# A change to a kernel

A Trainium2 kernel in raw Bass. Each change is traced through the code before it is run; then its result is given, and at the end why.

## The inputs

From the reference program:

~~~python
kernel_name = 'mk_gps_d4_gnn_r16_392c74'
~~~

The reference program's inputs, by name, type and shape:

~~~text
x: float32 [625, 512]
src: int32 [20625]
dst: int32 [20625]
edge_attr_32: float32 [20625, 32]
edge_attr_64: float32 [20625, 64]
edge_type_6: int32 [20625]
node_vec1: float32 [625, 1]
L0_gnn_Wq: float32 [512, 512]
L0_gnn_Wk: float32 [512, 512]
L0_gnn_Wv: float32 [512, 512]
L0_gnn_Wo: float32 [512, 512]
L0_gnn_ln1_g: float32 [512]
L0_gnn_ln1_b: float32 [512]
L0_gnn_ln2_g: float32 [512]
L0_gnn_ln2_b: float32 [512]
L0_gnn_W1: float32 [512, 128]
L0_gnn_b1: float32 [128]
L0_gnn_W2: float32 [128, 512]
L0_gnn_b2: float32 [512]
L0_mix_Wq: float32 [512, 512]
L0_mix_bq: float32 [512]
L0_mix_Wk: float32 [512, 512]
L0_mix_bk: float32 [512]
L0_mix_Wv: float32 [512, 512]
L0_mix_bv: float32 [512]
L0_mix_Wp: float32 [512, 512]
L0_mix_bp: float32 [512]
L0_mix_gamma_q: float32 [1]
L0_mix_beta_q: float32 [1]
L0_mix_gamma_k: float32 [1]
L0_mix_beta_k: float32 [1]
L0_mix_qG1: float32 [64, 64]
L0_mix_qG2: float32 [64, 64]
L0_mix_kG1: float32 [64, 64]
L0_mix_kG2: float32 [64, 64]
L0_ffn_Wg: float32 [512, 8]
L0_ffn_bg: float32 [8]
L0_ffn_W1: float32 [8, 512, 512]
L0_ffn_b1: float32 [8, 512]
L0_ffn_W2: float32 [8, 512, 512]
L0_ffn_b2: float32 [8, 512]
L1_gnn_f_w1: float32 [64, 16]
L1_gnn_f_b1: float32 [16]
L1_gnn_f_w2: float32 [16, 16]
L1_gnn_f_b2: float32 [16]
L1_gnn_s1_w: float32 [4, 16, 512]
L1_gnn_s1_b: float32 [4, 512]
L1_gnn_b1_w: float32 [4, 16, 512]
L1_gnn_b1_b: float32 [4, 512]
L1_gnn_wq: float32 [4, 512, 512]
L1_gnn_bq: float32 [4, 512]
L1_gnn_wk: float32 [4, 512, 512]
L1_gnn_bk: float32 [4, 512]
L1_gnn_wv: float32 [4, 512, 512]
L1_gnn_bv: float32 [4, 512]
L1_gnn_wo: float32 [4, 512, 512]
L1_gnn_bo: float32 [4, 512]
L1_gnn_s2_w: float32 [4, 16, 512]
L1_gnn_s2_b: float32 [4, 512]
L1_gnn_b2_w: float32 [4, 16, 512]
L1_gnn_b2_b: float32 [4, 512]
L1_gnn_m_w1: float32 [4, 512, 512]
L1_gnn_m_b1: float32 [4, 512]
L1_gnn_m_w2: float32 [4, 512, 512]
L1_gnn_m_b2: float32 [4, 512]
L1_mix_qkv_w: float32 [1536, 512]
L1_mix_qkv_b: float32 [1536]
L1_mix_out_w: float32 [512, 512]
L1_mix_out_b: float32 [512]
L1_mix_ln_gamma: float32 [512]
L1_mix_ln_beta: float32 [512]
L1_ffn_gate_w: float32 [8, 512]
L1_ffn_w1: float32 [8, 1024, 512]
L1_ffn_w2: float32 [8, 512, 1024]
L1_ffn_sg_gate: float32 [1024, 512]
L1_ffn_sg_up: float32 [1024, 512]
L1_ffn_sg_down: float32 [512, 1024]
L2_gnn_W_edge: float32 [96, 512]
L2_gnn_b_edge: float32 [512]
L2_gnn_W1: float32 [512, 512]
L2_gnn_b1: float32 [512]
L2_gnn_W2: float32 [512, 512]
L2_gnn_b2: float32 [512]
L2_mix_w_qkv: float32 [1536, 512]
L2_mix_w_proj: float32 [512, 512]
L2_mix_b_proj: float32 [512]
L2_ffn_w_gate: float32 [1408, 512]
L2_ffn_w_up: float32 [1408, 512]
L2_ffn_w_down: float32 [512, 1408]
L3_gnn_W_lower: float32 [512, 128]
L3_gnn_b_lower: float32 [128]
L3_gnn_W1: float32 [6, 128, 128]
L3_gnn_b1: float32 [128]
L3_gnn_W2: float32 [6, 128, 128]
L3_gnn_b2: float32 [128]
L3_gnn_W3: float32 [6, 128, 128]
L3_gnn_b3: float32 [128]
L3_gnn_W_upper: float32 [128, 512]
L3_gnn_b_upper: float32 [512]
L3_gnn_W_skip: float32 [512, 512]
L3_gnn_b_skip: float32 [512]
L3_mix_W_qkv: float32 [1536, 512]
L3_mix_W_out: float32 [512, 512]
L3_mix_b_out: float32 [512]
L3_ffn_pos_w: float32 [512, 1, 3]
L3_ffn_pos_b: float32 [512]
L3_ffn_qkv_w: float32 [1536, 512]
L3_ffn_qkv_b: float32 [1536]
L3_ffn_wo_w: float32 [512, 512]
L3_ffn_wo_b: float32 [512]
~~~

## The kernel

This version passes the check below. Parts that the changes do not touch are left out, as marked.

~~~python
from contextlib import ExitStack, contextmanager
import numpy as np
import concourse.bass as bass
from concourse import mybir
ALU = mybir.AluOpType
ACT = mybir.ActivationFunctionType
AX = mybir.AxisListType
F32 = mybir.dt.float32
F16 = mybir.dt.float16
BF16 = mybir.dt.bfloat16
I32 = mybir.dt.int32
U32 = mybir.dt.uint32
N = 625
D = 512
R = 125
NT = N // R
KB = D // 128
NP = N + 1
HALF = NP // 2
E = 20625
NCH = E // R
CPI = 5
FPI = 15
EF = 97
NREL = 6
WD = 32
NW = -(-N // WD)
WC = NREL * WD
WS = NT * WC
GC = 3
NG = NCH // GC
GW = 5
FAR = 64
TB = 2560
VS = 520
UC = 2048
RING = 8
NEXP = 8
H1B = 8
SUMS = 35
FB = 11
NBLK = 4
MASKED = -1.0e30
LEAST = -3.0e38
LN_EPS = 1.0e-5
TAU = 2 * np.pi
TAU_A = 6.28125
TAU_B = float(np.float32(TAU - TAU_A).view(np.int32) // 4096 * 4096 and
              (np.float32(TAU - TAU_A).view(np.int32) // 4096 * 4096).astype(np.int32).view(np.float32))
TAU_C = float(TAU - TAU_A - TAU_B)
ROUND = 1.5 * 2 ** 23
RINGS = {f"unit_full{s}": 16 for s in range(RING)} | {f"unit_free{s}": 1 for s in range(RING)}
def each(name, per, count):
    return {f"{name}{i}": per for i in range(count)}
# ... lines 55 to 61 stand in the diff
    "expert1": {k: 2 * v for k, v in RINGS.items()} | each("filled", 16, 2) | each("drained", 16, 2)
               | each("bank_filled", 5, 4) | each("bank_drained", 5, 4),
    "block": RINGS | each("filled", 31, 2) | each("drained", 31, 2)
             | each("bank_filled", 9, 4) | each("bank_drained", 9, 4)
             | dict(arrived=24, dve_step=40, pool_step=2, var_ready=2, rstd_ready=2,
                    max_ready=20, exp_done=20),
}
class Counts:
    def __init__(self):
        self.k, self.loops, self.slot, self.bank, self.unit = {}, [], 0, 0, 0
    def at(self, sem, k):
        for reg, per in self.loops:
            if per.get(sem.name, 0):
                k = reg * per[sem.name] + k
        return k
    def now(self, sem):
        return self.at(sem, self.k.get(sem.name, 0))
    def next(self, sem, by=1):
        self.k[sem.name] = self.k.get(sem.name, 0) + by
        return self.now(sem)
@contextmanager
def repeat(eng, c, name, times):
    with eng.Fori(0, times) as i:
        began = dict(c.k)
        c.loops.append((i, LOOPS[name]))
        yield i
        for sem, k in list(c.k.items()):
            by = k - began.get(sem, 0)
            if by:
                assert LOOPS[name].get(sem) == by, (name, sem, by, LOOPS[name].get(sem))
                c.k[sem] = k + (times - 1) * by
        c.loops.pop()
def gps_network(nc, t, out, n_units, stop=None):
    rel_dram = nc.dram_tensor("relation_counts", (NW, R, WS), F32, kind="Internal").ap()
    with ExitStack() as ctx:
        def sb(name, cols, dt=F32):
            return ctx.enter_context(nc.sbuf_tensor(name, [128, cols], dt))
        def sem(name):
            return ctx.enter_context(nc.semaphore(name))
        ring = sb("ring", RING * UC)
        X, XN, G, XT = sb("X", TB), sb("XN", TB), sb("G", TB), sb("XT", TB)
        arena = sb("arena", 4 * TB + NT * VS)
# ... lines 104 to 117 left out
        mx, nm = sb("mx", 4), sb("nm", 4)
        Z, rz = sb("Z", 16), sb("rz", 16)
        top, topi, topf = sb("top", 8 * NT), sb("topi", 8 * NT, U32), sb("topf", 8 * NT)
        wts, comb = sb("wts", 4 * NT), sb("comb", 8 * NT)
        kept = sb("kept", 600)
        emb, cond = sb("emb", NP), sb("cond", NP)
        def rows(buf, cols=D):
            return buf[:, 0:NT * cols].rearrange("p (r d) -> p r d", r=NT)
        def trans(buf, blocks=KB):
            return buf[:, 0:blocks * NP].rearrange("p (k n) -> p k n", k=blocks)
        Q0, K0, V0, A0, Y0 = (arena[:, a:b] for a, b in
                              ((0, TB), (TB, 2 * TB), (2 * TB, 2 * TB + NT * VS),
                               (2 * TB + NT * VS, 3 * TB + NT * VS), (3 * TB + NT * VS, 4 * TB + NT * VS)))
        Xr, XNr, Gr, XTt = rows(X), rows(XN), rows(G), trans(XT)
        QT, KT, YT, Ar = trans(Q0), trans(K0), trans(Y0), rows(A0)
        Kr, V = rows(K0), V0.rearrange("p (r d) -> p r d", r=NT)
        HT = arena[:, 0:FB * NP].rearrange("p (k n) -> p k n", k=FB)
        REL = arena[:, 0:NT * 768].rearrange("p (r d) -> p r d", r=NT)
        TOTW = arena[:, 0:NT * NW * WD].rearrange("p (r n) -> p r n", r=NT)
        TOT = TOTW[:, :, 0:NP]
        CNT = arena[:, NT * NW * WD:NT * NW * WD + NT * NP].rearrange("p (r n) -> p r n", r=NT)
        onehots = arena[:, 2 * NT * NW * WD:2 * NT * NW * WD + NT * NP]
        OH = onehots[:, 0:GC * NP // 2].bitcast(BF16).rearrange("p (b n) -> p b n", b=GC)
        OK = onehots[:, GC * NP // 2:GC * (NP + WC) // 2].bitcast(BF16).rearrange("p (b n) -> p b n", b=GC)
        OHF = onehots[:, 0:CPI * NP // 2].bitcast(BF16).rearrange("p (b n) -> p b n", b=CPI)
        at = 2 * NT * NW * WD + CPI * NP // 2
        parts = arena[:, at:at + (3 * CPI * 3 * EF + 1) // 2 + 1].bitcast(BF16)[:, 0:3 * CPI * 3 * EF]
        FP = parts.rearrange("p (b j a e) -> p b j a e", b=3, j=CPI, a=3)
# ... lines 146 to 151 stand in the diff
        stage = biases[:, 0:2 * WS].rearrange("p (b q t d) -> p b q t d", b=2, q=NT, t=NREL)
        B0 = biases[:, 0:NT * NP].rearrange("p (r n) -> p r n", r=NT)
        B1 = biases[:, NT * NP:2 * NT * NP].rearrange("p (r n) -> p r n", r=NT)
        loads = [arena[:, NT * 768:NT * 768 + GW * WS], biases[:, 0:GW * WS]]
        CR = [l.rearrange("p (w q t d) -> p w q t d", w=GW, q=NT, t=NREL) for l in loads]
        Pv = P[:, :].rearrange("p (b n) -> p b n", b=2)
        TMP = Pv
        P3 = biases[:, 0:3 * NP].rearrange("p (b n) -> p b n", b=3)
        left = G[:, 0:3 * NP].rearrange("p (b n) -> p b n", b=3)
        PTv = PT[:, :].rearrange("p (b j n) -> p b j n", b=2, j=NT)
        KVv = KV[:, :].rearrange("p (j d) -> p j d", j=4)
        PS = ctx.enter_context(nc.psum_tensor("PS", [128, 8, 512], F32))
        consts_landed = sem("consts_landed")
        unit_full = [sem(f"unit_full{s}") for s in range(RING)]
        unit_free = [sem(f"unit_free{s}") for s in range(RING)]
        filled = [sem(f"filled{s}") for s in range(2)]
        drained = [sem(f"drained{s}") for s in range(2)]
        bank_filled = [sem(f"bank_filled{s}") for s in range(4)]
        bank_drained = [sem(f"bank_drained{s}") for s in range(4)]
        arrived = sem("arrived")
        dve_step, act_step, pool_step = sem("dve_step"), sem("act_step"), sem("pool_step")
        var_ready, rstd_ready, rows_ready = sem("var_ready"), sem("rstd_ready"), sem("rows_ready")
        max_ready, exp_done, masked = sem("max_ready"), sem("exp_done"), sem("masked")
        spans_ready, spans_turned = sem("spans_ready"), sem("spans_turned")
        key_ready = sem("key_ready")
        onehot_ready = sem("onehot_ready")
        onehot_used = [sem(f"onehot_used{j}") for j in range(GC)]
        window_filled = [sem(f"window_filled{b}") for b in range(2)]
        window_read = [sem(f"window_read{b}") for b in range(2)]
# ... lines 181 to 187 stand in the diff
        elu_neg, elu_exp = sem("elu_neg"), sem("elu_exp")
        z_ready = sem("z_ready")
        abs_ready, scaled, quantised = sem("abs_ready"), sem("scaled"), sem("quantised")
        rel_landed = [sem("rel_landed0"), sem("rel_landed1")]
        passed = sem("passed")
        out_stored = sem("out_stored")
        CONSTS = 16 * 7
        def anchor(e):
            e.sem_inc(passed, 1)
        def meet(e, c):
            if c.loops:
                anchor(e)
            e.drain().then_inc(arrived, 1)
            e.wait_ge(arrived, c.next(arrived, 4))
            anchor(e)
        def slot_ap(s, p=128):
            return PS[0:p, 2 * s:2 * s + 2, 0:HALF]
        def scores_ap(s):
            return PS[0:R, 2 * s:2 * s + 2, :].rearrange("p b n -> p (b n)")[:, 0:N]
        def take_slot(pe, c):
            s = c.slot % 2
            c.slot += 1
            pe.wait_ge(drained[s], c.now(filled[s]))
            c.next(filled[s])
            c.next(drained[s])
            return s
        def take_bank(pe, c):
            b = c.bank % 4
            c.bank += 1
            pe.wait_ge(bank_drained[b], c.now(bank_filled[b]))
# ... lines 218 to 253 left out
        def release(e, s):
            e.sem_inc(unit_free[s], 1)
# ... lines 256 to 282 left out
        def pe_attend(pe, c, heads, dh, chosen):
# ... lines 284 to 293 left out
            def turn(i):
# ... lines 295 to 300 left out
                return b, c.now(filled[b])
# ... lines 302 to 322 left out
        def pe_attend_top(pe, c, heads, dh):
            for what, i in top_order(NT * heads):
# ... lines 325 to 341 left out
                pe.wait_ge(drained[b], c.now(filled[b]))
# ... lines 343 to 347 left out
        def pe_linear_attend(pe, c, krows):
# ... lines 349 to 354 left out
            for b in range(4):
                pe.wait_ge(bank_drained[b], c.now(bank_drained[b]))
# ... lines 357 to 362 left out
        def act_drain_T(act, c, dst, func, outs, bias=None, scale=None, freed=None, func_per=None):
            for o in range(outs):
                s = await_slot(act, c)
                if freed is not None and o == outs - 1:
                    release(act, freed)
                more = {}
                if bias is not None:
                    more["bias"] = bias(o)
                if scale is not None:
# ... lines 372 to 375 left out
        def act_drain_transposed(act, c, dst, bias=None):
            for r in range(NT):
                b = await_bank(act, c)
                src = PS[:, 4 + b, 0:KB * R].rearrange("p (k n) -> p k n", k=KB)
                if bias is None:
                    act.activation(dst[:, :, r * R:(r + 1) * R], src, ACT.Copy).then_inc(bank_drained[b], 1)
                else:
                    for k in range(KB):
                        ins = act.activation(dst[:, k, r * R:(r + 1) * R], src[:, k, :], ACT.Identity, bias=bias(k))
                    ins.then_inc(bank_drained[b], 1)
        def act_attend(act, c, heads, summed):
            total = NT * heads
            def exps(i):
# ... lines 389 to 391 left out
                more = dict(accum_out=Z[0:R, r % 2 * 8 + h:r % 2 * 8 + h + 1]) if summed else {}
# ... lines 393 to 398 left out
            for i in range(total):
                s = await_slot(act, c)
                act.activation(PTv[0:R, i % 2, 0:3, :], PS[0:R, 2 * s, 0:3 * R].rearrange("p (j n) -> p j n", j=3),
                               ACT.Copy)
                act.activation(PTv[0:R, i % 2, 3:5, :], PS[0:R, 2 * s + 1, 0:2 * R].rearrange("p (j n) -> p j n", j=2),
                               ACT.Copy).then_inc(drained[s], 1)
# ... lines 405 to 407 left out
        def act_attend_top(act, c, heads, scale):
# ... lines 409 to 414 left out
            for what, i in top_order(NT * heads):
# ... lines 416 to 423 left out
                act.activation(PTv[0:R, i % 2, 0:3, :], PS[0:R, 2 * s, 0:3 * R].rearrange("p (j n) -> p j n", j=3),
                               ACT.Copy)
                act.activation(PTv[0:R, i % 2, 3:5, :], PS[0:R, 2 * s + 1, 0:2 * R].rearrange("p (j n) -> p j n", j=2),
                               ACT.Copy).then_inc(drained[s], 1)
                if ahead:
                    exps()
        def act_linear_attend(act, c, scale):
            for j in range(4):
                b = await_bank(act, c)
                act.activation(KVv[0:64, j, 0:65], PS[0:64, 4 + b, 0:65], ACT.Copy, scale=scale)
                act.activation(KVv[64:128, j, 65:130], PS[64:128, 4 + b, 65:130], ACT.Copy,
                               scale=scale).then_inc(bank_drained[b], 1)
            pass_slots(c, NT)
        def dve_norm(v, c, src, dst, gain=None, shift=None, cond=False, signal=None, stats=True):
# ... lines 438 to 440 left out
            v.wait_ge(dve_step, c.now(dve_step))
            anchor(v)
            for r in range(NT):
                ins = v.bn_aggr(mv[0:R, 2 * r:2 * r + 2], st[0:R, 6 * r:6 * r + 6])
            ins.then_inc(var_ready, 1)
            c.next(var_ready)
            v.wait_ge(rstd_ready, c.next(rstd_ready))
            for r in range(NT):
                ins = v.tensor_scalar(dst[0:R, r, :], src[0:R, r, :], mv[0:R, 2 * r:2 * r + 1], rs[0:R, r:r + 1],
                                      ALU.subtract, ALU.mult)
                if gain is None and not cond:
                    ins.then_inc(rows_ready, 1)
                    k = c.next(rows_ready)
                else:
                    ins.then_inc(dve_step, 1)
                    k = c.next(dve_step)
            if gain is not None:
# ... lines 458 to 475 left out
        def pool_rstd(g, c):
            g.wait_ge(var_ready, c.next(var_ready))
            anchor(g)
            g.tensor_scalar(rs[0:R, :], mv[0:R, :].rearrange("p (r a) -> p r a", a=2)[:, :, 1], LN_EPS, None,
                            ALU.add).then_inc(pool_step, 1)
            g.wait_ge(pool_step, c.next(pool_step))
# ... lines 482 to 486 left out
        def dve_drain_rows(v, c, dst, row=None, freed=()):
            for r in range(NT):
# ... lines 489 to 493 left out
                if row is None:
                    ins = v.tensor_copy(dst(r), p)
                else:
                    ins = v.tensor_tensor(dst(r), p, row(r), ALU.add)
                ins.then_inc(bank_drained[b], 1)
        def tile_of(buf):
            return lambda r: buf[0:R, r, :]
        def await_own_banks(e, c):
            for b in range(4):
                e.wait_ge(bank_drained[b], c.now(bank_drained[b]))
        def await_own_slots(e, c):
            for s in range(2):
                e.wait_ge(drained[s], c.now(drained[s]))
        def dve_values(v, c, freed, bias=None):
            for r in range(NT):
# ... lines 509 to 513 left out
                if bias is None:
                    ins = v.tensor_copy(dst, src)
                else:
                    ins = v.tensor_tensor(dst, src, bias.rearrange("p (h d) -> p h d", d=64), ALU.add)
                ins.then_inc(bank_drained[b], 1)
        def dve_accumulate(v, c, dst, freed, row=None, stats=False):
# ... lines 520 to 523 left out
            for r in range(NT + 1):
# ... lines 525 to 531 left out
                if r > 0:
                    v.wait_ge(*written)
                    anchor(v)
                    v.bn_stats(st[0:R, 6 * (r - 1):6 * r], dst[0:R, r - 1, :]).then_inc(dve_step, 1)
                    c.next(dve_step)
                if r < NT:
                    written = bank_drained[b], c.now(bank_drained[b])
        def dve_attend(v, c, heads, dh, bias, scale):
            total = NT * heads
            def score(i):
                r, h = divmod(i, heads)
                s = await_slot(v, c)
                anchor(v)
# ... lines 545 to 547 left out
                v.wait_ge(drained[s], c.now(drained[s]))
# ... lines 549 to 573 left out
        def dve_linear_attend(v, c, guard):
            pass_banks(c, 4)
            for r in range(NT):
# ... lines 577 to 579 left out
                if guard is not None:
# ... lines 581 to 585 left out
                    v.wait_ge(dve_step, c.now(dve_step))
                    v.reciprocal(rz[0:R, z0:z0 + 8], rz[0:R, z0:z0 + 8]).then_inc(dve_step, 1)
                    v.wait_ge(dve_step, c.next(dve_step))
                for b in range(2):
                    dst = Ar[0:R, r, b * 256:(b + 1) * 256].rearrange("p (h d) -> p h d", d=64)
                    if guard is None:
                        ins = v.tensor_copy(dst, pairs[b][:, :, 0:64])
                    else:
                        ins = v.tensor_tensor(dst, pairs[b][:, :, 0:64],
                                              rz[0:R, z0 + 4 * b:z0 + 4 * b + 4].unsqueeze(2).to_broadcast([R, 4, 64]),
                                              ALU.mult)
                ins.then_inc(drained[s], 1)
# ... lines 598 to 606 left out
        def dve_gate(v, c, row=None):
# ... lines 608 to 611 left out
            if row is None:
# ... lines 613 to 616 left out
            v.wait_ge(bank_drained[b], c.now(bank_drained[b]))
# ... lines 618 to 620 left out
            v.wait_ge(dve_step, c.now(dve_step))
            for r in range(NT):
                ins = v.max_index(topi[0:R, 8 * r:8 * r + 8], top[0:R, 8 * r:8 * r + 8], logits[:, 8 * r:8 * r + 8])
            topv = top[0:R, :].rearrange("p (r e) -> p r e", e=8)
            w = wts[0:R, :].rearrange("p (a r) -> p a r", a=4)
            v.tensor_tensor(w[:, 0, :], topv[:, :, 1], topv[:, :, 0], ALU.subtract).then_inc(elu_neg, 1)
            c.next(elu_neg)
            v.wait_ge(elu_neg, c.now(elu_neg))
# ... lines 629 to 643 left out
            v.wait_ge(dve_step, c.now(dve_step))
# ... lines 645 to 656 left out
        def dve_expert(v, c, weight, freed):
            for r in range(NT):
# ... lines 659 to 667 left out
                anchor(v)
                v.scalar_tensor_tensor(out=Xr[0:R, r, :], in0=PS[0:R, 4 + b, :], scalar=weight(r),
                                       in1=Xr[0:R, r, :], op0=ALU.mult, op1=ALU.add).then_inc(bank_drained[b], 1)
        def dve_gated(v, c, blocks, freed):
            for o in blocks:
                g = c.slot % 2
                pass_slots(c, 1)
                v.wait_ge(drained[g], c.now(drained[g]))
# ... lines 676 to 680 left out
        def dve_embedding(v, c, s):
            def settle(ins):
                ins.then_inc(dve_step, 1)
# ... lines 684 to 696 left out
        def dve_attend_top(v, c, heads, dh, scale):
            total = NT * heads
            def settle(ins):
                ins.then_inc(dve_step, 1)
                v.wait_ge(dve_step, c.next(dve_step))
            def score(i):
                s = await_slot(v, c)
                scores, rest, most = scores_ap(s), left[0:R, i % 3, 0:N], top[0:R, i % 2 * 16:i % 2 * 16 + 16]
                settle(v.max(most[:, 0:8], scores))
                settle(v.match_replace(rest, most[:, 0:8], scores, LEAST))
                v.tensor_scalar(nm[0:R, i % 4:i % 4 + 1], most[:, 0:1], -scale, None, ALU.mult).then_inc(max_ready, 1)
                settle(v.max(most[:, 8:16], rest))
                settle(v.match_replace(rest, most[:, 8:16], rest, LEAST))
                return s, c.now(drained[s])
            def select(i):
# ... lines 712 to 714 left out
                v.scalar_tensor_tensor(out=P3[0:R, i % 3, 0:N], in0=left[0:R, i % 3, 0:N], scalar=0.5 * LEAST,
# ... lines 716 to 728 left out
            v.wait_ge(masked, c.now(masked))
# ... lines 730 to 740 left out
            i = 0
            us = [x % RING for x in range(c.unit - 9, c.unit)]
            for u, s in enumerate(us):
                for k in range(KB if u < 8 else 3):
                    i += 1
                    g.wait_ge(scaled, i)
                    at = i % 2 * 512
                    g.tensor_tensor(U(s, k * D, (k + 1) * D), SG[:, at:at + 512], QZ[:, at:at + 512],
                                    ALU.mult).then_inc(quantised, 1)
        def window_range(e, w):
            first, past, off = (e.value_load(ranges[0:1, bass.ds(w + k * NW, 1)], min_val=lo, max_val=hi)
                                for k, lo, hi in ((0, 0, NG - 1), (1, 1, NG), (2, FAR - NG, FAR + NW * NG)))
            return first, past, off
        combv = comb[:, 0:8 * NT].rearrange("p (r e) -> p r e", e=8)
        AB, SG = G[:, 0:1024], G[:, 1024:2048]
        SC, QZ = A0[:, 0:1024], A0[:, 1024:2048]
        def load_order(l):
            return (2, 3, 0, 1) if l % 2 else (0, 1, 2, 3)
        stages = ["edges", "l0a", "l0f", "l1a", "l1f", "l2a", "l2f", "l3a", "l3f"]
        def on(stage):
            return stop is None or stages.index(stage) <= stages.index(stop)
        block = ctx.enter_context(nc.Block())
        @block.sync
        def _(sp):
            for dst, src in ((ident[:, :], t["ident"]), (iota[0:R, :], t["iota"]), (iota8[:, :], t["iota8"]),
                             (edges_i[0:R, :], t["edges"]), (Xr[0:R, :, :], t["x"].rearrange("(r p) d -> p r d", p=R)),
                             (emb[0:64, 0:N], t["noise"]), (spans[:, :], t["spans"])):
# ... lines 768 to 773 stand in the diff
                      sp.wait_ge(unit_free[s], i)
                      sp.dma_start(U(s), t["units"][i * RING + s]).then_inc(unit_full[s], 16)
            for s in range(n_units % RING if n_units >= RING else 0):
                sp.wait_ge(unit_free[s], n_units // RING)
                sp.dma_start(U(s), t["units"][n_units // RING * RING + s]).then_inc(unit_full[s], 16)
            sp.wait_ge(out_stored, 16)
        @block.gpsimd
        def _(g):
            c = Counts()
            g.memset(XT[:, :], 0.0)
            g.memset(arena[:, 2 * TB:], 0.0)
            g.wait_ge(consts_landed, CONSTS)
            meet(g, c)
            for buf in (P, PT, KV, AGT):
                g.memset(buf[:, :], 0.0)
            g.memset(ones[:, :], 1.0)
            g.memset(cond[:, :], 1.0)
            g.memset(hf[:, :], -0.5)
            for b in range(2):
                g.sem_inc(window_added[b], 1)
                c.next(window_added[b])
                c.next(window_read[b])
            with repeat(g, c, "window", NW // 2) as i:
                for b in range(2):
                    g.wait_ge(window_read[b], c.next(window_read[b]))
                    anchor(g)
                    dst = TOTW[0:R, :, bass.ds((i * 2 + b) * WD, WD)]
                    for k in range(1, NREL):
                        ins = g.tensor_tensor(dst, stage[0:R, b, :, 0, :] if k == 1 else dst,
                                              stage[0:R, b, :, k, :], ALU.add)
                        if k < NREL - 1:
                            ins.then_inc(pool_step, 1)
                            g.wait_ge(pool_step, c.next(pool_step))
                            anchor(g)
# ... lines 808 to 828 stand in the diff
            meet(g, c)
            def ones_column():
                g.memset(V[0:R, :, :].rearrange("p r (h d) -> p (r h) d", d=65)[:, :, 64:65], 1.0)
            def settle(ins):
                ins.then_inc(pool_step, 1)
                g.wait_ge(pool_step, c.next(pool_step))
            def add_rows(dst, row):
                for r in range(NT):
                    ins = g.tensor_tensor(dst[0:R, r, :], dst[0:R, r, :], row(r), ALU.add)
                settle(ins)
            def linear_mix(more=()):
                ones_column()
                for row in more:
                    add_rows(Xr, row)
                meet(g, c)
                meet(g, c)
                meet(g, c)
                meet(g, c)
            if on("l0a"):
                pool_rstd(g, c)
                meet(g, c)
                pass_units(c, 2)
                meet(g, c)
                meet(g, c)
                pool_rstd(g, c)
                pool_rstd(g, c)
                meet(g, c)
                pass_units(c, 4)
# ... lines 857 to 867 left out
            if on("l1a"):
# ... lines 869 to 872 left out
                with repeat(g, c, "block", NBLK):
# ... lines 874 to 936 left out
        def _(pe):
            c = Counts()
# ... lines 939 to 950 left out
                mm = pe.matmul(PS[0:1, 2, k * NW:(k + 1) * NW], found[0:NW, 140 + k:141 + k], rhs, start=True, stop=True)
            mm.then_inc(spans_turned, 1)
            pe.wait_ge(spans_ready, 4)
            for j in range(GC):
                pe.sem_inc(onehot_used[j], FAR + 1)
            for b in range(2):
                c.next(window_read[b])
            with repeat(pe, c, "window", NW // 2) as i:
                for b in range(2):
                    pe.wait_ge(window_read[b], c.now(window_read[b]))
                    c.next(window_read[b])
                    for q in range(3):
                        pe.matmul(PS[0:R, 3 * b + q, 0:2 * WC], zeros[0:R, 0:R], zeros[0:R, 0:2 * WC],
                                  start=True, stop=True)
                    first, past, off = window_range(pe, i * 2 + b)
                    with pe.Fori(first, past) as group:
                        for j in range(GC):
                            pe.wait_ge(onehot_ready, (group + off) * GC + (j + 1))
                            for q in range(NT):
                                mm = pe.matmul(PS[0:R, 3 * b + q // 2, q % 2 * WC:q % 2 * WC + WC],
                                               OH[0:R, j, q * R:(q + 1) * R], OK[0:R, j, :], start=False, stop=False,
                                               skip_group_check=True)
                            mm.then_inc(onehot_used[j], 1)
                    pe.drain().then_inc(window_filled[b], 1)
                    c.next(window_filled[b])
            meet(pe, c)
            for q in range(NT):
                pe.matmul(PS[0:R, q, 0:3 * EF], zeros[0:R, 0:R], zeros[0:R, 0:3 * EF], start=True, stop=True)
# ... lines 979 to 984 stand in the diff
                    for j in range(CPI):
                        pe.wait_ge(feat_onehot_ready, c.next(feat_onehot_ready))
                        for q in range(NT):
                            mm = pe.matmul(PS[0:R, q, 0:3 * EF], OHF[0:R, j, q * R:(q + 1) * R],
                                           FP[0:R, b, j, :, :].rearrange("p a e -> p (a e)"), start=False, stop=False,
                                           skip_group_check=True)
                        used = feat_used[j] if j < CPI - 1 else fe_used[b]
                        mm.then_inc(used, 1)
                        c.next(used)
            meet(pe, c)
            meet(pe, c)
            b = take_slot(pe, c)
            for j in range(NT):
                mm = pe.transpose(PS[0:EF, 2 * b + j // 3, j % 3 * R:(j % 3 + 1) * R], rest[0:R, j * EF:(j + 1) * EF],
                                  ident[0:R, 0:R])
            mm.then_inc(filled[b], 1)
            for r in range(NT):
                b = take_slot(pe, c)
                for j in range(NT):
                    mm = pe.transpose(PS[0:R, 2 * b + j // 3, j % 3 * R:(j % 3 + 1) * R],
                                      CNT[0:R, j, r * R:(r + 1) * R], ident[0:R, 0:R])
                mm.then_inc(filled[b], 1)
            meet(pe, c)
            def norm_T(src=XNr):
                pe_transpose_rows(pe, c, src)
            def linear_mix(krows):
                meet(pe, c)
# ... lines 1012 to 1067 left out
            if on("l0f"):
# ... lines 1069 to 1085 left out
                with repeat(pe, c, "expert0", 2):
# ... lines 1087 to 1093 left out
            if on("l1a"):
# ... lines 1095 to 1111 left out
                with repeat(pe, c, "block", NBLK):
# ... lines 1113 to 1138 left out
                    pe.sem_inc(bank_filled[b], 1)
# ... lines 1140 to 1150 left out
            if on("l1f"):
# ... lines 1152 to 1157 left out
                with repeat(pe, c, "expert1", 2):
# ... lines 1159 to 1217 left out
            if on("l3a"):
# ... lines 1219 to 1223 left out
                for l in range(3):
# ... lines 1225 to 1243 left out
                    for b in range(4):
                        pe.wait_ge(bank_drained[b], c.now(bank_drained[b]))
                await_own_slots(pe, c)
                pe_project_rows(pe, c, [(sbb, 1)], YT, nk=1, wo=768)
                s = unit(pe, c)
                pe_project_rows(pe, c, [(s, KB)], XTt)
                meet(pe, c)
                release(pe, sa)
                release(pe, sbb)
                release(pe, sc)
                qkv(XTt, True)
                linear_mix(Kr)
            if on("l3f"):
                norm_T()
                sd = unit(pe, c)
                meet(pe, c)
                meet(pe, c)
                qkv(YT, False)
                pe_attend_top(pe, c, 8, 64)
                meet(pe, c)
                pe_transpose_rows(pe, c, Ar, signalled=False)
                await_own_banks(pe, c)
                s = unit(pe, c)
                pe_project_rows(pe, c, [(s, KB)], YT)
                meet(pe, c)
        @block.scalar
        def _(act):
# ... lines 1271 to 1279 stand in the diff
                c.next(window_read[b])
                c.next(window_stored[b], 16)
                c.next(window_added[b])
            with repeat(act, c, "window", NW // 2) as i:
                for b in range(2):
                    act.wait_ge(window_stored[b], c.now(window_stored[b]))
                    act.wait_ge(window_added[b], c.now(window_added[b]))
                    act.wait_ge(window_filled[b], c.next(window_filled[b]))
                    c.next(window_added[b])
                    for q in range(3):
                        n = min(2, NT - 2 * q)
                        ins = act.activation(
                            stage[0:R, b, 2 * q:2 * q + n, :, :].rearrange("p q t d -> p q d t"),
                            PS[0:R, 3 * b + q, 0:n * WC].rearrange("p (q d t) -> p q d t", q=n, t=NREL), ACT.Copy)
                    ins.then_inc(window_read[b], 1)
                    act.wait_ge(window_read[b], c.next(window_read[b]))
                    act.dma_start(rel_dram[bass.ds(i * 2 + b, 1)].rearrange("w p c -> p (w c)"),
# ... lines 1297 to 1309 stand in the diff
            act.wait_ge(elu_neg, c.next(elu_neg))
            act.activation(CNT[0:R, :, :], CNT[0:R, :, :], ACT.Ln).then_inc(elu_exp, 1)
            c.next(elu_exp)
            meet(act, c)
            s = await_slot(act, c)
            act.activation(AGT[0:EF, 0:3 * R], PS[0:EF, 2 * s, 0:3 * R], ACT.Copy)
            act.activation(AGT[0:EF, 3 * R:N], PS[0:EF, 2 * s + 1, 0:2 * R], ACT.Copy).then_inc(drained[s], 1)
            for r in range(NT):
                s = await_slot(act, c)
                act.activation(B0[0:R, r, 0:3 * R], PS[0:R, 2 * s, 0:3 * R], ACT.Copy)
                act.activation(B0[0:R, r, 3 * R:N], PS[0:R, 2 * s + 1, 0:2 * R], ACT.Copy).then_inc(drained[s], 1)
            meet(act, c)
            def norm_T(dst=XTt):
                act_drain_transposed(act, c, dst)
            def column(s, at):
                return lambda o: U(s, at + o, at + o + 1)
            def qkv(krow, qbias=None, kbias=None, scale=(None, None)):
                f = ACT.Copy if qbias is None else ACT.Identity
                s = unit(act, c)
                act_drain_T(act, c, halves(QT), f, KB, bias=qbias, scale=scale[0], freed=s)
                s = unit(act, c)
                if krow:
                    pass_banks(c, NT)
                else:
                    act_drain_T(act, c, halves(KT), f, KB, bias=kbias, scale=scale[1], freed=s)
                pass_units(c, 1)
                pass_banks(c, NT)
                meet(act, c)
            def linear_mix(scale=1.0):
                meet(act, c)
                act_linear_attend(act, c, scale)
# ... lines 1341 to 1348 left out
            if on("l0a"):
# ... lines 1350 to 1367 left out
                for j in range(KB):
                    s = await_slot(act, c)
                    act.activation(TMP[:, j % 2, :].rearrange("p (h n) -> p h n", h=2), slot_ap(s),
                                   ACT.Copy).then_inc(drained[s], 1)
                    pass_slots(c, 1)
                    act.wait_ge(drained[1 - s], c.now(drained[1 - s]))
                    act.activation(QT[:, j, :], YT[:, j, :], ACT.Square, scale=0.125)
                for r in range(NT):
                    b = await_bank(act, c)
                    act.activation(TMP[0:R, r % 2, 0:D], PS[0:R, 4 + b, :], ACT.Copy).then_inc(bank_drained[b], 1)
                    pass_banks(c, 1)
                    act.wait_ge(bank_drained[(b + 1) % 4], c.now(bank_drained[(b + 1) % 4]))
                    act.activation(Gr[0:R, r, :], Ar[0:R, r, :], ACT.Square, scale=0.125)
                linear_mix()
            if on("l0f"):
# ... lines 1383 to 1386 left out
                act.activation(kept[:, 0:32], U(sd, 40, 72), ACT.Copy)
# ... lines 1388 to 1390 left out
                act.activation(Pv[0:8, 0, 0:3 * R], PS[0:8, 2 * s, 0:3 * R], ACT.Copy)
                act.activation(Pv[0:8, 0, 3 * R:N], PS[0:8, 2 * s + 1, 0:2 * R], ACT.Copy).then_inc(drained[s], 1)
                pass_banks(c, NT)
                meet(act, c)
                with repeat(act, c, "expert0", 2) as i:
# ... lines 1396 to 1402 left out
            if on("l1a"):
# ... lines 1404 to 1416 left out
                with repeat(act, c, "block", NBLK):
# ... lines 1418 to 1437 left out
                    act.sem_inc(bank_drained[b], 1)
# ... lines 1439 to 1445 left out
            if on("l1f"):
# ... lines 1447 to 1452 left out
                with repeat(act, c, "expert1", 2):
# ... lines 1454 to 1466 left out
            if on("l2a"):
# ... lines 1468 to 1471 left out
                act_drain_T(act, c, halves(YT), ACT.Copy, KB)
# ... lines 1473 to 1501 left out
            if on("l3a"):
# ... lines 1503 to 1511 left out
                for l in range(3):
# ... lines 1513 to 1515 left out
                    for j in range(NT):
                        s = await_slot(act, c)
                        act.activation(REL[0:R, j, :].rearrange("p (h n) -> p h n", h=2),
                                       PS[0:R, 2 * s:2 * s + 2, 0:384], ACT.Copy).then_inc(drained[s], 1)
# ... lines 1520 to 1549 left out
        def _(v):
            c = Counts()
            v.memset(arena[:, 0:2 * TB], 0.0)
            v.wait_ge(consts_landed, CONSTS)
            for a in range(3):
                v.tensor_copy(edges_f[0:R, a, :], edges_i[0:R, a * NCH:(a + 1) * NCH])
            meet(v, c)
            def step(ins):
                ins.then_inc(dve_step, 1)
# ... lines 1559 to 1579 left out
            v.tensor_tensor(steps, past, first, ALU.subtract).then_inc(spans_ready, 1)
# ... lines 1581 to 1583 left out
            step(v.scalar_tensor_tensor(out=row[:, 2 * NW:3 * NW], in0=row[:, 2 * NW:3 * NW], scalar=float(FAR),
                                        in1=row[:, 0:NW], op0=ALU.add, op1=ALU.subtract))
            v.tensor_copy(ranges[0:1, :], row).then_inc(spans_ready, 1)
            v.wait_ge(spans_ready, 4)
            v.sem_inc(onehot_ready, GC * FAR)
            with repeat(v, c, "window", NW // 2) as i:
                for b in range(2):
                    anchor(v)
                    v.tensor_scalar(wkey[0:R, b, :], edges_f[0:R, 2, :], spans[0:R, bass.ds(2 * NW + i * 2 + b, 1)],
                                    None, ALU.subtract).then_inc(key_ready, 1)
                    v.wait_ge(key_ready, c.next(key_ready))
                    anchor(v)
                    first, past, off = window_range(v, i * 2 + b)
                    with v.Fori(first, past) as group:
                        for j in range(GC):
                            v.wait_ge(onehot_used[j], group + off + 1)
                            anchor(v)
                            v.tensor_scalar(OH[0:R, j, :], iota[0:R, :], edges_f[0:R, 0, bass.ds(group * GC + j, 1)],
                                            None, ALU.is_equal)
                            v.tensor_scalar(OK[0:R, j, :], iota[0:R, 0:WC], wkey[0:R, b, bass.ds(group * GC + j, 1)],
                                            None, ALU.is_equal).then_inc(onehot_ready, 1)
            anchor(v)
            meet(v, c)
            for used in feat_used[0:CPI - 1] + fe_used:
                c.next(used)
            with repeat(v, c, "feature", NCH // FPI) as i:
                for b in range(3):
                    v.wait_ge(feat_landed[b], c.next(feat_landed[b], 16))
                    anchor(v)
                    v.tensor_copy(FP[0:R, b, :, 0, :], FE[0:R, b, :].rearrange("p (j e) -> p j e", j=CPI)
# ... lines 1614 to 1619 stand in the diff
                        else:
                            p = fe_used[(b - 1) % 3]
                            v.wait_ge(p, c.at(p, c.k.get(p.name, 0)))
                            c.next(fe_used[b])
                        anchor(v)
                        v.tensor_scalar(OHF[0:R, j, :], iota[0:R, :], edges_f[0:R, 0, bass.ds(i * FPI + (b * CPI + j), 1)],
                                        None, ALU.is_equal).then_inc(feat_onehot_ready, 1)
                        c.next(feat_onehot_ready)
            meet(v, c)
            v.tensor_reduce(rest[0:R, :].rearrange("p (q e) -> p q e", q=NT),
                            PS[0:R, 0:NT, 0:3 * EF].rearrange("p q (a e) -> p q e a", a=3), AX.X, ALU.add)
            v.tensor_scalar(CNT[0:R, :, :], TOT[0:R, :, :], 1.0, None, ALU.max).then_inc(elu_neg, 1)
            c.next(elu_neg)
            v.tensor_scalar(TOT[0:R, :, :], TOT[0:R, :, :], 1.0, -MASKED, ALU.min, ALU.mult).then_inc(dve_step, 1)
            v.wait_ge(dve_step, c.next(dve_step))
            v.tensor_scalar(TOT[0:R, :, :], TOT[0:R, :, :], MASKED, None, ALU.add).then_inc(dve_step, 1)
            v.wait_ge(dve_step, c.next(dve_step))
            v.wait_ge(elu_exp, c.next(elu_exp))
            v.scalar_tensor_tensor(out=B1[0:R, :, :], in0=CNT[0:R, :, :], scalar=float(np.sqrt(128.0)),
                                   in1=TOT[0:R, :, :], op0=ALU.mult, op1=ALU.add)
            v.scalar_tensor_tensor(out=CNT[0:R, :, :], in0=CNT[0:R, :, :], scalar=8.0,
                                   in1=TOT[0:R, :, :], op0=ALU.mult, op1=ALU.add)
            meet(v, c)
            pass_slots(c, NT + 1)
            meet(v, c)
            def norm_X(stats=False):
                dve_norm(v, c, Xr, XNr, stats=stats)
                pass_banks(c, NT)
            def qkv_tail(krow, kbias=None, vbias=None, values=True):
# ... lines 1649 to 1651 left out
                if krow:
                    row = None if kbias is None else (lambda r: kbias)
# ... lines 1654 to 1659 left out
                else:
                    row = None if vbias is None else (lambda r: vbias)
# ... lines 1662 to 1674 left out
            if on("l0a"):
# ... lines 1676 to 1693 left out
                v.wait_ge(dve_step, c.now(dve_step))
                dve_norm(v, c, Ar, Ar, gain=U(sa, 1024, 1536, R), shift=U(sa, 1536, 2048, R), signal=dve_step)
                v.wait_ge(dve_step, c.now(dve_step))
# ... lines 1697 to 1706 left out
                for j in range(KB):
                    b = c.slot % 2
                    pass_slots(c, 1)
                    v.wait_ge(drained[b], c.now(drained[b]))
# ... lines 1711 to 1713 left out
                for r in range(NT):
                    b = c.bank % 4
                    pass_banks(c, 1)
                    v.wait_ge(bank_drained[b], c.now(bank_drained[b]))
# ... lines 1718 to 1721 left out
            if on("l0f"):
# ... lines 1723 to 1730 left out
                with repeat(v, c, "expert0", 2) as i:
# ... lines 1732 to 1737 left out
            if on("l1a"):
# ... lines 1739 to 1746 left out
                with repeat(v, c, "block", NBLK):
# ... lines 1748 to 1777 left out
            if on("l1f"):
# ... lines 1779 to 1783 left out
                with repeat(v, c, "expert1", 2) as i:
# ... lines 1785 to 1808 left out
            if on("l2f"):
# ... lines 1810 to 1812 left out
                for what, i in quantise_order():
                    if what == "sum":
# ... lines 1815 to 1823 left out
                        v.wait_ge(bank_drained[b], c.now(bank_drained[b]))
# ... lines 1825 to 1832 left out
            if on("l3a"):
# ... lines 1834 to 1839 left out
                for row, free in ((U(sbb, 1280, 1792, R), False), (U(sc, 0, 512, R), True)):
                    s = unit(v, c) if free else None
                    for r in range(NT):
# ... lines 1843 to 1847 left out
                        v.wait_ge(bank_drained[b], c.now(bank_drained[b]))
# ... lines 1849 to 1851 left out
                    v.wait_ge(dve_step, c.now(dve_step))
# ... lines 1853 to 1856 left out
            if on("l3f"):
# ... lines 1858 to 1860 left out
                for k in range(KB):
                    y, x = YT[:, k, 0:N], XTt[:, k, 0:N]
                    w = [U(sd, 512 + 3 * k + j, 513 + 3 * k + j) for j in range(3)]
                    def settle(ins):
                        ins.then_inc(dve_step, 1)
# ... lines 1866 to 1984 left out
def arrays_of(a):
    ids = np.stack([np.asarray(a[n]).reshape(NCH, R).T for n in ("src", "dst", "edge_type_6")], 1)
    feats = np.ones((E, EF), np.float32)
    feats[:, 0:64] = np.asarray(a["edge_attr_64"])
    feats[:, 64:96] = np.asarray(a["edge_attr_32"])
# ... lines 1990 to 1994 left out
    return {
        "x": np.asarray(a["x"]),
        "edges": np.ascontiguousarray(ids.reshape(R, 3 * NCH)),
        "feats": np.ascontiguousarray(feats.reshape(NCH // CPI, CPI, R, EF).transpose(0, 2, 1, 3)
                                      .reshape(NCH // CPI, R, CPI * EF)),
# ... lines 2000 to 2017 left out
~~~

## The check

Each version is built for the chip and then run in the instruction-level simulator with its race detector on. The run must end, and the outputs must be finite and agree with the reference within bounds. A version can fail by a data race, a semaphore race, a deadlock, NaN or inf, wrong values, a read of memory that it has not written, or a refusal by the build. The simulator fills memory that was never written with NaN and refuses most reads of bytes that still belong to an earlier tile.

## Change 1, to the kernel above

~~~diff
--- before.py
+++ after.py
@@ -55,7 +55,7 @@
 LOOPS = {
     "window": each("window_filled", 1, 2) | each("window_read", 1, 2) | each("window_stored", 16, 2)
               | each("window_added", 1, 2) | dict(key_ready=2, pool_step=2 * (NREL - 2)),
-    "feature": dict(feat_onehot_ready=FPI, feat_first=3, feat_split=3, pool_step=6) | each("feat_landed", 16, 3)
+    "feature": dict(feat_onehot_ready=FPI, feat_first=3, feat_left=3, feat_second=3, feat_split=3) | each("feat_landed", 16, 3)
                | each("feat_used", FPI // CPI, CPI - 1) | each("fe_used", 1, 3),
     "expert0": RINGS | each("filled", 8, 2) | each("drained", 8, 2) | each("bank_filled", 5, 4)
                | each("bank_drained", 5, 4),
@@ -146,6 +146,7 @@
         at += (3 * CPI * 3 * EF + 1) // 2 + 1
         FE = arena[:, at:at + 3 * CPI * EF].rearrange("p (b n) -> p b n", b=3)
         rest = arena[:, at + 3 * CPI * EF:at + 4 * CPI * EF]
+        left_over = rest[0:R, :].rearrange("p (j e) -> p j e", j=CPI)
         edges_i = G[:, 0:3 * NCH].bitcast(I32)
         edges_f = G[:, 3 * NCH:6 * NCH].rearrange("p (a c) -> p a c", a=3)
         wkey = G[:, 6 * NCH:8 * NCH].rearrange("p (b c) -> p b c", b=2)
@@ -181,7 +182,8 @@
         window_stored = [sem(f"window_stored{b}") for b in range(2)]
         window_added = [sem(f"window_added{b}") for b in range(2)]
         feat_landed = [sem(f"feat_landed{b}") for b in range(3)]
-        feat_first, feat_split = sem("feat_first"), sem("feat_split")
+        feat_first, feat_left, feat_second, feat_split = (
+            sem(name) for name in ("feat_first", "feat_left", "feat_second", "feat_split"))
         feat_onehot_ready = sem("feat_onehot_ready")
         feat_used = [sem(f"feat_used{j}") for j in range(CPI)]
         fe_used = [sem(f"fe_used{b}") for b in range(3)]
@@ -768,6 +770,14 @@
                 sp.dma_start(dst, src).then_inc(consts_landed, 16)
             for s in range(min(RING, n_units)):
                 sp.dma_start(U(s), t["units"][s]).then_inc(unit_full[s], 16)
+            c = Counts()
+            for b in range(3):
+                sp.dma_start(FE[0:R, b, :], t["feats"][b]).then_inc(feat_landed[b], 16)
+                c.next(fe_used[b])
+            with repeat(sp, c, "feature", NCH // FPI - 1) as i:
+                for b in range(3):
+                    sp.wait_ge(fe_used[b], c.next(fe_used[b]))
+                    sp.dma_start(FE[0:R, b, :], t["feats"][i * 3 + (3 + b)]).then_inc(feat_landed[b], 16)
             if n_units >= 2 * RING:
               with sp.Fori(1, n_units // RING) as i:
                 for s in range(RING):
@@ -808,21 +818,17 @@
                     ins.then_inc(window_added[b], 1)
                     c.next(window_added[b])
             meet(g, c)
-            left = rest[0:R, :].rearrange("p (j e) -> p j e", j=CPI)
+            g.sem_inc(feat_split, 1)
+            c.next(feat_split)
             with repeat(g, c, "feature", NCH // FPI):
                 for b in range(3):
-                    x = FE[0:R, b, :].rearrange("p (j e) -> p j e", j=CPI)
                     g.wait_ge(feat_first, c.next(feat_first))
-                    for out_, a, of, sem_ in ((left, 0, x, pool_step), (None, 1, left, pool_step),
-                                              (FP[0:R, b, :, 2, :], 1, left, feat_split)):
-                        anchor(g)
-                        if out_ is None:
-                            ins = g.tensor_copy(FP[0:R, b, :, 1, :], of)
-                        else:
-                            ins = g.tensor_tensor(out_, of, FP[0:R, b, :, a, :], ALU.subtract)
-                        ins.then_inc(sem_, 1)
-                        g.wait_ge(sem_, c.next(sem_))
-            anchor(g)
+                    g.wait_ge(feat_split, c.now(feat_split))
+                    c.next(feat_split)
+                    anchor(g)
+                    g.tensor_tensor(left_over, FE[0:R, b, :].rearrange("p (j e) -> p j e", j=CPI),
+                                    FP[0:R, b, :, 0, :], ALU.subtract).then_inc(feat_left, 1)
+                    c.next(feat_left)
             meet(g, c)
             g.memset(B0[0:R, :, N:NP], MASKED)
             meet(g, c)
@@ -979,6 +985,7 @@
             for used in feat_used[0:CPI - 1] + fe_used:
                 pe.sem_inc(used, 1)
                 c.next(used)
+            c.next(feat_split)
             with repeat(pe, c, "feature", NCH // FPI):
                 for b in range(3):
                     pe.wait_ge(feat_split, c.next(feat_split))
@@ -1271,9 +1278,6 @@
             c = Counts()
             act.wait_ge(consts_landed, CONSTS)
             meet(act, c)
-            for b in range(3):
-                act.dma_start(FE[0:R, b, :], t["feats"][b]).then_inc(feat_landed[b], 16)
-                c.next(feat_landed[b], 16)
             for b in range(2):
                 act.sem_inc(window_read[b], 1)
                 act.sem_inc(window_stored[b], 16)
@@ -1297,13 +1301,11 @@
                                   biases[0:R, b * WS:(b + 1) * WS]).then_inc(window_stored[b], 16)
                     c.next(window_stored[b], 16)
             meet(act, c)
-            for used in fe_used:
-                c.next(used)
-            with repeat(act, c, "feature", NCH // FPI - 1) as i:
+            with repeat(act, c, "feature", NCH // FPI):
                 for b in range(3):
-                    act.wait_ge(fe_used[b], c.next(fe_used[b]))
-                    act.dma_start(FE[0:R, b, :], t["feats"][i * 3 + (3 + b)]).then_inc(feat_landed[b], 16)
-                    c.next(feat_landed[b], 16)
+                    act.wait_ge(feat_left, c.next(feat_left))
+                    act.activation(FP[0:R, b, :, 1, :], left_over, ACT.Copy).then_inc(feat_second, 1)
+                    c.next(feat_second)
             meet(act, c)
             for b in range(2):
                 act.wait_ge(window_stored[b], c.now(window_stored[b]))
@@ -1614,6 +1616,12 @@
                                   ).then_inc(feat_first, 1)
                     c.next(feat_first)
                     for j in range(CPI):
+                        if j == 2:
+                            v.wait_ge(feat_second, c.next(feat_second))
+                            anchor(v)
+                            v.tensor_tensor(FP[0:R, b, :, 2, :], left_over, FP[0:R, b, :, 1, :],
+                                            ALU.subtract).then_inc(feat_split, 1)
+                            c.next(feat_split)
                         if j < CPI - 1:
                             v.wait_ge(feat_used[j], c.now(feat_used[j]))
                             c.next(feat_used[j])
~~~

### Trace

1. Hunks in order, no judgement yet.
- LOOPS "feature": `pool_step=6` leaves, `feat_left=3` and `feat_second=3` come in.
- `left_over`: a `[R, 5, 97]` view of `rest`.
- Semaphores `feat_left` and `feat_second` are added.
- sync: three first loads of `FE` and a 10-trip reload loop, placed after the unit loads.
- gpsimd: primes `feat_split`, then only computes `left_over`.
- PE: counts the priming of `feat_split`.
- scalar: the first `FE` loads, which stood after a `meet`, are removed.
- scalar: the reload loop becomes an 11-trip copy into `FP[..., 1, :]`.
- vector: at `j == 2` it writes `FP[..., 2, :]` and increments `feat_split`.

2. Do the loop counts satisfy the assertion in `repeat`? NCH = 20625/125 = 165 and FPI = 15, so there are 11 trips. Per trip, gpsimd advances `feat_first`, `feat_split` and `feat_left` by 3 each. Scalar advances `feat_left` and `feat_second` by 3. Vector advances `feat_landed` by 16 per slot, `feat_first`, `feat_second` and `feat_split` by 3, `feat_onehot_ready` by 15, `feat_used` by 3 and `fe_used` by 1. Sync advances each `fe_used[b]` by 1. All match the table.

3. Does `feat_split` work as a turn token? Gpsimd raises it to 1, and trip 0, b=0 waits for `c.now` = 1. It writes `left_over`, scalar copies it, vector subtracts and brings the value to 2. Gpsimd at b=1 waits for 2 and at b=2 for 3. Trip 5, b=0 waits for 16, and the last block, trip 10, b=2, waits for 30+3 = 33. PE starts at count 1 and waits for 2 at its first block and 34 at its last; 33 vector increments plus the priming one give 34. Vector's first increment follows `feat_second`, which follows `feat_left`, which follows gpsimd's wait for 1. No other increment can therefore stand in for the priming one.

4. Is the single `left_over` overwritten early? The next gpsimd write waits for vector's increment for the previous block. That instruction waited for `feat_second`, so scalar had already read too. Both readers are finished. `c.next(feat_second)` gives 1 at the first block, 16 at trip 5, b=0, and 33 at the end, matching scalar's increments.

5. Can vector and PE block each other? Vector at block b, j=0 and j=1, waits for PE's use of the previous block's one-hots. PE needs that previous block's `feat_split`, given at its own `j == 2`, before these waits. At j=4 the wait on `fe_used[(b - 1) % 3]` concerns the previous block as well. In the first block the PE `sem_inc(used, 1)` lines cover the waits. No cycle appears.

6. Are `FP` and `FE` slots reused safely? Sync counts 1 for the priming, so its trip 0 waits for `fe_used[0]` >= 2, the last matmul of block 0. That matmul waited for `feat_split`, which follows gpsimd's read of `FE`. Vector's new `FP` write waits for the reloaded `FE`, after PE's reads. Scalar and vector write planes 1 and 2 later still. The last sync trip, i=9, b=2, loads index 27+5 = 32, the last of 33. Reloads are ordered.

7. Are the new operands legal? Scalar reads fp32 SBUF and writes bf16 SBUF; vector mixes fp32 and bf16 in SBUF, all starting at partition 0. `left_over` is 485 columns, the width of `rest`. Nothing here touches PSUM.

8. The first three `FE` loads have moved. What did the old place guarantee? Scalar issued them after `act.wait_ge(consts_landed, CONSTS)` and `meet(act, c)`. The new ones are on sync, straight after the unit loads: `sp.dma_start(FE[0:R, b, :], t["feats"][b]).then_inc(feat_landed[b], 16)`. No wait stands before them in the hunk, and sync has no `meet`; that barrier counts four arrivals.

9. Who else writes those bytes at the start? Gpsimd opens with `g.memset(arena[:, 2 * TB:], 0.0)`, before its own first `meet`. Arena has 4*2560 + 5*520 = 12840 columns, and the memset covers 5120 to 12840. For `FE`, `at` starts at 2*5*20*32 + 5*626//2 = 6400 + 1565 = 7965. The parts add (4365+1)//2 + 1 = 2184, giving 10149. `FE` is therefore columns 10149 to 11604, wholly inside the memset.

10. Is there any indirect order? Sync's constants and units carry no wait. The memset has no `then_inc`; its completion is only visible through gpsimd's `meet`, which sync does not observe. Gpsimd's `wait_ge(consts_landed, CONSTS)` comes after its memset and concerns the seven constants, not `feat_landed`. Queue order on sync says nothing about gpsimd, as the Trainium skill's architecture page states that engines run in parallel and synchronise only through semaphores. So the DMA write and the memset write to the same bytes are unordered. If the memset landed last, the first feature blocks would be zeros; the detector meets the conflict regardless of timing.

11. Do the later users of the region hide another fault? In the window phase the one-hots end at 6400+939+1227 = 8566, below `FE` at 10149. They overlap only `FP`, which is written after a `meet`. Vector's initial memset stops at 5120. The unit refills wait behind the feature loop on sync, but the feature phase needs no units, so no hang follows.

12. Weighing: the split hand-over, counts and operands hold. The unguarded `FE` load against the opening arena memset is present on every schedule and is met at the very start, before any value could differ. The forecast is a data race in SBUF.

Verdict before the run: it fails with a data race (chance of passing: 4 in 100).

### Result

The version failed with a data race.

~~~text
RaceCondition: Single-core race (core 0)
WRITE(arena) without proper synchronization with prior op WRITE(arena) which is Pool instruction #6, but this WRITE is only synchronized with Pool instructions through #4. The current op is SDMA packets on HWDGE queue of SP (qSPDynamicHW) engines 0,1,2,3,4 (#15 on engine 0).
Prior Instruction I-194 :  PL Memset out=[dt.float32@arena_set+5120:[[12840, 128], [1, 7720]]] mode=Const constant=0 
Current Instruction I-67 :  SP DMACopy out=[dt.float32@arena_set+10149:[[12840, 125], [1, 485]]] in=[dt.float32@in_feats_set:[[485, 125], [1, 485]]] queue=qSPDynamicHW mode=Copy oob_is_err=True cce_op=AluOpType.bypass single_packet=False ant_dge_precooked=True  update:S[feat_landed0]+=16
~~~

## Trying a fix

Steps 8 to 10 found it: I-67 is sync's load of `FE` at column 10149, and I-194 is gpsimd's memset of 7720 columns from 5120. Sync must see that memset complete before loading; the first `meet` already announces it through `arrived`.

~~~diff
--- before.py
+++ after.py
@@ -772,4 +772,5 @@
                 sp.dma_start(U(s), t["units"][s]).then_inc(unit_full[s], 16)
             c = Counts()
+            sp.wait_ge(arrived, c.next(arrived, 4))
             for b in range(3):
                 sp.dma_start(FE[0:R, b, :], t["feats"][b]).then_inc(feat_landed[b], 16)
~~~

Sync waits for `arrived` to reach 4, which includes gpsimd's drain after its memset. The constants and first units are already queued, so the barrier can complete. Increments of the second `meet` follow each engine's own wait for 4, hence the counted ones, so sync's wait should be no semaphore race. Sync adds no arrival, leaving the other counts alone. The remaining risk is a second fault in the new feature hand-over or in left-out lines. Chance of passing: 88 in 100.

The patched version failed with a data race.

~~~text
RaceCondition: Single-core race (core 0)
WRITE(biases) without proper synchronization with prior op READ(biases) that updates window_stored0 to 176, but this WRITE only waited on window_stored0 >= 160. The prior op is SDMA packets on HWDGE queue of Activation (qActDynamicHW) engines 0,1,2,3,4 (#18 on engine 0).
Prior Instruction I-7015 : ACT DMACopy out=[dt.float32@relation_counts_set:R[Activation_tmp_7013][[960, 125], [1, 960]], R64[Activation_bcreg1_lo:Activation_bcreg1_hi]] in=[dt.float32@biases_set:[[6260, 125], [1, 960]], R64[Activation_bcreg1_lo:Activation_bcreg1_hi]] queue=qActDynamicHW mode=Copy oob_is_err=True cce_op=AluOpType.bypass single_packet=False ant_dge_precooked=True  update:S[window_stored0]+=16
Current Instruction I-316 :  PL Memset out=[dt.float32@biases_set+625:[[6260, 125], [626, 5]]] mode=Const constant=4048155338 
~~~

### A second try, on top of the first

The first fault is gone; another that it hid now shows. I-7015 is scalar's last slot-0 store of `stage`: priming gives 16, ten window trips bring `window_stored0` to 176, and the last trip waits only for 160. I-316 is gpsimd's `g.memset(B0[0:R, :, N:NP], MASKED)`, from `biases` column 625 in steps of 626, inside the stored columns. Scalar's wait for 176 stands after the feature `meet`, beside that memset. Before the change, the `FE` reloads followed the stores on scalar's queue. Within a ring, a later packet's write follows an earlier packet's read, so `feat_landed` carried the order. Moving those reloads to sync removed it. Scalar must wait for both stores before arriving at that `meet`, which also covers slot 1 and leaves the reloads on sync.

~~~diff
--- before.py
+++ after.py
@@ -1308,7 +1308,7 @@
                     act.activation(FP[0:R, b, :, 1, :], left_over, ACT.Copy).then_inc(feat_second, 1)
                     c.next(feat_second)
-            meet(act, c)
             for b in range(2):
                 act.wait_ge(window_stored[b], c.now(window_stored[b]))
+            meet(act, c)
             act.wait_ge(elu_neg, c.next(elu_neg))
             act.activation(CNT[0:R, :, :], CNT[0:R, :, :], ACT.Ln).then_inc(elu_exp, 1)
~~~

Scalar now arrives at the barrier only after both stores reach 176, so gpsimd's memset follows their reads. No count changes, and the stores depend on nothing in the feature phase, so the earlier wait cannot block. A remaining risk is another order that the old scalar queue supplied silently, in a left-out line. The feature hand-over appears to have run up to this memset, which favours a pass. Chance of passing: 90 in 100.

The patched version passed the check.

The run confirms both orders in the simulator; the patched version was not run on a chip. The patch cures both faults and keeps the reloads on sync, giving up the early start of the first `FE` loads and the stores' overlap with that `meet`. "inside the stored columns" is too wide: 625 lies in slot 0, 1251 and 1877 in slot 1, 2503 and 3129 in neither. Try 1 assumes PE's first `meet`, in left-out lines.

## Why change 1 failed

The deciding rule is in the Trainium skill's architecture page: engines run in parallel and synchronise only through semaphores. Before the change, scalar issued the first feature loads after `meet(act, c)`, and gpsimd drains its memset before it arrives there.

The second fault turns on the order within a ring. A later packet's write comes after an earlier packet's read there, and nothing is ordered across engines. The reloads on scalar's queue used to stand behind the window stores. Both move 125 rows, and the messages show that a store and an `FE` load each use engines 0 to 4. So vector's wait on `feat_landed` showed that those stores had read `biases`, and gpsimd learned it through the `meet`. On sync's queue the reloads say nothing about them. A wait for the stores must then be ordered before gpsimd writes `B0`; the patch puts it in scalar before the `meet`, and a wait in gpsimd before its memset would give the same order.

A chip is exposed too, since an opening memset landing last would put zeros over feature data. How often that would happen is not run.

The trace in hindsight. The forecast was right, by the real cause. Steps 8 to 10 decided it; step 9's columns 10149 and 5120 agree with the message.

Step 11 is false at "the one-hots end at 6400+939+1227 = 8566". `OK` ends at `GC * (NP + WC) // 2` = 3*818//2 = 1227, which already includes the 939 of `OH`, so the end is 7627. Its "They overlap only `FP`" is false too: `FP` starts at 7965, above 7627. The conclusion that these one-hots stay below `FE` survives.

The trace also never asks what orders the last window stores before gpsimd's `B0` memset once scalar issues no feature loads behind them. The first try's run reported that pair.

The first failing run does not settle the token counts of steps 3 to 6. The patched version runs that same hand-over cleanly in the simulator.

To carry over. When a DMA moves to another issuing engine, list the waits and barriers it stood behind, and check that the new engine is still ordered after every earlier access to the destination bytes, opening memsets included. List also the earlier DMAs on its old queue, and check that whoever overwrites their source is still ordered after their reads, for example by its own wait or by another engine's wait followed by a barrier.
